# A change to a kernel

A Trainium2 kernel in raw Bass. Each change is traced through the code before it is run; then its result is given, and at the end why.

## The inputs

From the reference program:

~~~python
kernel_name = 'mk_lm_tower_d1_tok_ids1024_r4_bd1f98'
~~~

The reference program's inputs, by name, type and shape:

~~~text
x: int32 [32, 128]
L0_tok_emb0: float32 [5000, 256]
L0_tok_emb1: float32 [5000, 64]
L0_tok_emb2: float32 [40000, 16]
L0_tok_emb3: float32 [217735, 4]
L0_tok_proj0: float32 [256, 256]
L0_tok_proj1: float32 [256, 64]
L0_tok_proj2: float32 [256, 16]
L0_tok_proj3: float32 [256, 4]
L0_attn_W_kqv: float32 [256, 768]
L0_attn_b_kqv: float32 [768]
L0_attn_W_proj: float32 [256, 256]
L0_attn_b_proj: float32 [256]
L0_attn_slopes: float32 [16]
L0_ffn_gate_weight: float32 [32, 256]
L0_ffn_gate_up_proj: float32 [32, 384, 256]
L0_ffn_down_proj: float32 [32, 256, 192]
~~~

## The kernel

This version passes the check below. Parts that the changes do not touch are left out, as marked.

~~~python
import concourse.bass as bass
from concourse import mybir
from contextlib import ExitStack
def kernel_body(
    nc: bass.Bass,
    tokens: bass.AP,
    emb0: bass.AP,
    emb1: bass.AP,
    emb2: bass.AP,
    emb3: bass.AP,
    proj0: bass.AP,
    proj1: bass.AP,
    proj2: bass.AP,
    proj3: bass.AP,
    w_kqv: bass.AP,
    b_kqv: bass.AP,
    w_proj: bass.AP,
    b_proj: bass.AP,
    slopes: bass.AP,
    gate_weight: bass.AP,
    gate_up_proj: bass.AP,
    down_proj: bass.AP,
    out: bass.AP,
):
    fp32, bf16, i32 = mybir.dt.float32, mybir.dt.bfloat16, mybir.dt.int32
    ALU = mybir.AluOpType
    ACT = mybir.ActivationFunctionType
    AX = mybir.AxisListType
    P = 128
    NB, S = tokens.shape
    DM = emb0.shape[1]
    KC = DM // P
    NTOK = NB * S
    EMBS = [emb0, emb1, emb2, emb3]
    PROJS = [proj0, proj1, proj2, proj3]
    WIDTHS = [e.shape[1] for e in EMBS]
    STARTS = [sum(WIDTHS[:n]) for n in range(4)]
    FIRST_ID = [sum(e.shape[0] for e in EMBS[:n]) for n in range(4)]
    EW = sum(WIDTHS)
    ER = EW - KC * P
    H = slopes.shape[0]
    D = DM // H
    NC = 4
    HC = H // NC
    PAIRS = P // (2 * D)
    NE, F2, _ = gate_up_proj.shape
    F = F2 // 2
    F1 = F - P
    CAP = 256
    CC = CAP // P
    XW = DM + NE
    NEG = 1e30
    BIG = float(1 << 24)
    EPS = 1e-5
    QSCALE = -float(D) ** -0.5
    def head_of(c, j):
        return (j // 2) * 2 * PAIRS + 2 * c + j % 2
    xrow = nc.dram_tensor("xrow", (NTOK + CAP, XW), fp32).ap()
    counts_dram = nc.dram_tensor("counts_dram", (NB, NE, S), bf16).ap()
    ctx = ExitStack()
    with ctx:
        def sb(name, shape, dt=fp32):
            return ctx.enter_context(nc.sbuf_tensor(name, shape, dt))
        def pb(name, shape, dt=fp32):
            return ctx.enter_context(nc.psum_tensor(name, shape, dt))
        def sem(name):
            return ctx.enter_context(nc.semaphore(name))
# ... lines 68 to 76 left out
        minus_half = sb("minus_half", [P, 1])
# ... lines 78 to 101 left out
        wproj = sb("wproj", [P, KC, DM])
# ... lines 103 to 106 left out
        h_all = sb("h_all", [P, NB, DM])
        hb = sb("hb", [P, 2, DM])
        st1 = sb("st1", [P, 2, 6])
        mv1 = sb("mv1", [P, 2, 2])
        ve1 = sb("ve1", [P, 2, 1])
        rs1 = sb("rs1", [P, 2, 1])
# ... lines 113 to 122 left out
        yT = sb("yT", [P, 2, DM])
        h1 = sb("h1", [P, 2, DM])
        st2 = sb("st2", [P, 2, 6])
        mv2 = sb("mv2", [P, 2, 2])
        ve2 = sb("ve2", [P, 2, 1])
        rs2 = sb("rs2", [P, 2, 1])
        xr = sb("xr", [P, 2, XW])
# ... lines 130 to 134 left out
        ex = sb("ex", [P, 2, NE])
        mask = sb("mask", [P, 2, NE], bf16)
        seen = sb("seen", [P, 2, NE], bf16)
        exm = sb("exm", [P, 2, NE])
        esum = sb("esum", [P, 2, 1])
        rsum = sb("rsum", [P, 2, 1])
# ... lines 141 to 150 left out
        before = sb("before", [NB, 2, CAP])
# ... lines 152 to 179 left out
        yT_ps, ln1T_ps = bank[5][:, 0:DM], bank[5][:, 0:DM]
        proj_ps = bank[6][:, 0:DM]
# ... lines 182 to 207 left out
        h_copied = sem("h_copied")
        st1_done = sem("st1_done")
        mv1_done = sem("mv1_done")
        var1_ready = sem("var1_ready")
        rs1_ready = sem("rs1_ready")
        hb_ready = sem("hb_ready")
# ... lines 214 to 228 left out
        y_ready = sem("y_ready")
        yT_done = sem("yT_done")
        yT_copied = sem("yT_copied")
        proj_done = sem("proj_done")
        h1_ready = sem("h1_ready")
        st2_done = sem("st2_done")
        mv2_done = sem("mv2_done")
        var2_ready = sem("var2_ready")
        rs2_ready = sem("rs2_ready")
# ... lines 238 to 241 left out
        logit_copied = sem("logit_copied")
# ... lines 243 to 247 left out
        ex_ready = sem("ex_ready")
        exm_ready = sem("exm_ready")
        rsum_ready = sem("rsum_ready")
        row_ready = sem("row_ready")
        cnt_done = sem("cnt_done")
        cnt_copied = sem("cnt_copied")
        h1_out = [sem(f"h1_out{n}") for n in range(2)]
        row_out = [sem(f"row_out{n}") for n in range(2)]
# ... lines 256 to 286 left out
        AHEAD, BEHIND = 3, 3
        FULL_LO, FULL_HI = BEHIND + 1, NB - AHEAD - 1
        def steps(eng, step):
            for i in range(-AHEAD, FULL_LO):
                step(i, i % 2, lambda lag, i=i: 0 <= i + lag < NB)
            with eng.Fori(FULL_LO // 2, FULL_HI // 2) as t:
                for par in range(2):
                    step(2 * t + par, par, lambda lag: True)
            for i in range(FULL_HI, NB + BEHIND):
                step(i, i % 2, lambda lag, i=i: 0 <= i + lag < NB)
        def known(v):
            return isinstance(v, int)
        def wait(eng, s, v):
            if not known(v) or v > 0:
                eng.wait_ge(s, v)
        @block.sync
        def _(sp):
# ... lines 304 to 310 left out
            sp.dma_start(wkqv[:], w_kqv.rearrange("(c p) n -> p c n", p=P)).then_inc(weights_in, 16)
            sp.dma_start(wproj[:], w_proj.rearrange("(c p) n -> p c n", p=P)).then_inc(weights_in, 16)
            sp.dma_start(vbias[:], b_kqv[2 * DM:3 * DM].partition_broadcast(P)).then_inc(weights_in, 16)
            sp.dma_start(pbias[:], b_proj.partition_broadcast(P)).then_inc(weights_in, 16)
            sp.wait_ge(zeros_ready, 1)
            sp.dma_start(xrow[NTOK:NTOK + CAP, :].rearrange("(c p) w -> p c w", p=P), zeros[:]).then_inc(spare_out, 16)
            sp.dma_start(out[NTOK:NTOK + CAP, :].rearrange("(c p) w -> p c w", p=P),
                         zeros[:, :, 0:DM]).then_inc(spare_out, 16)
            def step(i, par, has):
                if has(-1):
                    b, p = i - 1, 1 - par
                    wait(sp, h1_ready, b + 1)
                    sp.dma_start(out[bass.ds(b * S, S), :], h1[:, p, :]).then_inc(h1_out[p], 16)
                if has(-2):
                    b, p = i - 2, par
                    wait(sp, row_ready, b + 1)
                    sp.dma_start(xrow[bass.ds(b * S, S), :], xr[:, p, :]).then_inc(row_out[p], 16)
                if has(-3):
                    b, p = i - 3, 1 - par
                    wait(sp, cnt_copied, b + 1)
                    sp.dma_start(counts_dram[bass.ds(b, 1), :, :].rearrange("b e s -> e (b s)"),
                                 cnt[:, p, :]).then_inc(cnt_out[p], 16)
            steps(sp, step)
# ... lines 334 to 338 left out
            def load(e, p, t):
                if not (known(e) and e < 2):
                    wait(sp, guT_done, e - 1)
                    wait(sp, dnT_done, e - 1)
                rows = gate_up_proj[bass.ds(e, 1), :, :].rearrange("e (a f) h -> f (e a) h", a=2)
                sp.dma_start(gu[:, p, 0:3:2, :], rows[0:P, :, :]).then_inc(gu_in[p], 16)
                for a in range(2):
                    sp.dma_start(gu[a * F1:(a + 1) * F1, p, 1, :], rows[P:F, a, :]).then_inc(gu_in[p], 16)
                sp.dma_start(dn[:, p, :, :], down_proj[bass.ds(e, 1), :, :].rearrange("e (c p) f -> p (e c) f", p=P)
                             ).then_inc(dn_in[p], 16)
# ... lines 349 to 356 left out
        def _(pool):
            nc.gpsimd.memset(ident[:], 0.0).then_inc(pool_step, 1)
            nc.gpsimd.memset(upper_f[:], 1.0).then_inc(pool_step, 1)
            nc.gpsimd.memset(minus_half[:], -0.5)
            nc.gpsimd.iota(rel_i[:], pattern=[[1, S]], base=0, channel_multiplier=-1)
# ... lines 362 to 364 left out
            nc.gpsimd.iota(slotp_i[:], pattern=[[P, CC]], base=0, channel_multiplier=1)
            pool.wait_ge(pool_step, 2)
            nc.gpsimd.affine_select(out=ident[:], in_=ident[:], compare_op=ALU.not_equal, fill=1.0, base=0,
                                    pattern=[[-1, P]], channel_multiplier=1)
            nc.gpsimd.affine_select(out=upper_f[:], in_=upper_f[:], compare_op=ALU.is_ge, fill=0.0, base=0,
                                    pattern=[[1, P]], channel_multiplier=-1).then_inc(pool_const, 1)
            def prepare_gather(b, p, t):
                wait(pool, embT_done, b - 1)
                wait(pool, gathered[p], 64 * t)
                nc.gpsimd.tensor_copy(idx[:, p, :], ids_all[:, bass.ds(b, 1), :].rearrange("p b n -> p (b n)")
                                      ).then_inc(idx_copied, 1)
                nc.gpsimd.memset(emb[:, p, :], 0.0).then_inc(emb_clear, 1)
                wait(pool, emb_clear, b + 1)
                wait(pool, idx_copied, b + 1)
            def gather(p):
                for n in range(4):
                    nc.gpsimd.indirect_dma_start(
                        out=emb[:, p, STARTS[n]:STARTS[n] + WIDTHS[n]], out_offset=None, in_=EMBS[n],
                        in_offset=bass.IndirectOffsetOnAxis(ap=idx[:, p, n:n + 1], axis=0),
                        bounds_check=EMBS[n].shape[0] - 1, oob_is_err=False).then_inc(gathered[p], 16)
            def step(i, par, has, t):
                if has(-1):
                    b, p = i - 1, 1 - par
                    wait(pool, var2_ready, b + 1)
                    nc.gpsimd.tensor_tensor(rs2[:, p, :], ve2[:, p, :], minus_half[:], ALU.pow).then_inc(rs2_ready, 1)
                if has(2):
                    b, p = i + 2, par
                    wait(pool, var1_ready, b + 1)
                    nc.gpsimd.tensor_tensor(rs1[:, p, :], ve1[:, p, :], minus_half[:], ALU.pow).then_inc(rs1_ready, 1)
                if has(3):
                    prepare_gather(i + 3, 1 - par, t(3))
                if has(0):
                    b, p = i, par
                    wait(pool, h1_ready, b - 1)
                    nc.gpsimd.tensor_tensor(hb[:, p, :], h_all[:, bass.ds(b, 1), :].rearrange("p b n -> p (b n)"),
                                            pbias[:], ALU.add).then_inc(hb_ready, 1)
                if has(3):
                    gather(1 - par)
            pool.wait_ge(ids_ready, 1)
            pool.wait_ge(weights_in, 64)
            for i in range(-AHEAD, FULL_LO):
                step(i, i % 2, lambda lag, i=i: 0 <= i + lag < NB, lambda lag, i=i: (i + lag) // 2)
            with pool.Fori(FULL_LO // 2, FULL_HI // 2) as t:
                for par in range(2):
                    step(2 * t + par, par, lambda lag: True, lambda lag: t + (par + lag) // 2)
            for i in range(FULL_HI, NB + BEHIND):
                step(i, i % 2, lambda lag, i=i: 0 <= i + lag < NB, lambda lag, i=i: (i + lag) // 2)
            pool.wait_ge(spare_out, 32)
            for n in range(2):
                pool.wait_ge(row_out[n], 16 * NB // 2)
                pool.wait_ge(h1_out[n], 16 * NB // 2)
            def fetch(e, p, t):
                wait(pool, rows_ready, e + 1)
                wait(pool, xg_in[p], 16 * CC * t)
                wait(pool, xgT_done, e - 1)
                wait(pool, wcol_ready, e - 1)
                nc.gpsimd.tensor_copy(gidx[:, p, :], rows_all[:, bass.ds(e, 1), :].rearrange("p e c -> p (e c)")
                                      ).then_inc(gidx_copied, 1)
                pool.wait_ge(spare_out, 32)
                wait(pool, gidx_copied, e + 1)
                for c in range(CC):
                    nc.gpsimd.indirect_dma_start(
                        out=xg[:, p, c, :], out_offset=None, in_=xrow,
                        in_offset=bass.IndirectOffsetOnAxis(ap=gidx[:, p, c:c + 1], axis=0),
                        bounds_check=NTOK + CAP - 1, oob_is_err=False).then_inc(xg_in[p], 16)
            def add(e, p, t):
                if known(e) and e == 0:
                    pass
                else:
                    wait(pool, added[1 - p], 16 * CC * (t + p))
                nc.gpsimd.tensor_copy(sidx[:, p, :], rows_all[:, bass.ds(e, 1), :].rearrange("p e c -> p (e c)")
                                      ).then_inc(sidx_copied, 1)
                pool.wait_ge(spare_out, 32)
                wait(pool, eo_ready, e + 1)
                wait(pool, sidx_copied, e + 1)
                for c in range(CC):
                    nc.gpsimd.indirect_dma_start(
                        out=out, out_offset=bass.IndirectOffsetOnAxis(ap=sidx[:, p, c:c + 1], axis=0),
                        in_=eo[:, p, c, :], in_offset=None, bounds_check=NTOK + CAP - 1, oob_is_err=True,
                        compute_op=ALU.add).then_inc(added[p], 16)
            fetch(0, 0, 0)
            fetch(1, 1, 0)
# ... lines 447 to 453 left out
        def _(act):
            def exps(i, p, c):
                wait(act, min_ready, NC * i + c + 1)
                for j in range(HC):
                    last = nc.scalar.activation(sc[:, p, c, j, :], sc[:, p, c, j, :], ACT.Exp,
                                                bias=mn[:, p, c, j:j + 1], scale=-1.0)
                last.then_inc(prob_ready, 1)
            def probT_copy(i, c):
                wait(act, probT_done, NC * i + c + 1)
                wait(act, pv_done, NC * i + c - 1)
                nc.scalar.copy(pT[:, c % 2, :, :], probT_ps[c % 2][:].rearrange("p (j s) -> p j s", j=HC)
                               ).then_inc(probT_copied, 1)
            def step(i, par, has):
                if has(2):
                    b, p = i + 2, par
                    wait(act, embT_done, b + 1)
                    nc.scalar.copy(embT[:, p, 0:KC * P], embT_ps[:, 0:KC * P])
                    nc.scalar.copy(embT[0:ER, p, KC * P:], embT_ps[0:ER, KC * P:(KC + 1) * P]).then_inc(embT_copied, 1)
                if has(0):
                    exps(i, par, 0)
                if has(-1):
                    b, p = i - 1, 1 - par
                    wait(act, yT_done, b + 1)
                    nc.scalar.copy(yT[:, p, :], yT_ps).then_inc(yT_copied, 1)
                if has(2):
                    b = i + 2
                    wait(act, h_done, b + 1)
                    nc.scalar.copy(h_all[:, bass.ds(b, 1), :].rearrange("p b n -> p (b n)"), h_ps).then_inc(h_copied, 1)
                if has(0):
                    exps(i, par, 1)
                    exps(i, par, 2)
                if has(1):
                    b, p = i + 1, 1 - par
                    wait(act, ln1T_done, b + 1)
                    nc.scalar.copy(ln1T[:, p, :], ln1T_ps).then_inc(ln1T_copied, 1)
                if has(0):
                    probT_copy(i, 0)
                    exps(i, par, 3)
                    probT_copy(i, 1)
                if has(-2):
                    b, p = i - 2, par
                    wait(act, ln2T_done, b + 1)
                    nc.scalar.copy(ln2T[:, p, :], ln2T_ps).then_inc(ln2T_copied, 1)
                if has(0):
                    probT_copy(i, 2)
                    probT_copy(i, 3)
                if has(-2):
                    b, p = i - 2, par
                    wait(act, nmax_ready, b + 1)
                    nc.scalar.activation(ex[:, p, :], logits[:, p, :], ACT.Exp, bias=nmax[:, p, :]).then_inc(ex_ready, 1)
            steps(act, step)
            def weights(e, p):
                wait(act, guT_done, e + 1)
                nc.scalar.copy(guT[:, p, 0, :], guT_ps[0][:, 0:F2])
                wait(act, dnT_done, e + 1)
                nc.scalar.copy(dnT[:, p, 0, :], dnT_ps[:, 0:DM])
                nc.scalar.copy(dnT[0:F1, p, 1, :], dnT_ps[0:F1, DM:2 * DM]).then_inc(wT_copied_act, 1)
                wait(act, xgT_done, e + 1)
                nc.scalar.copy(xgT[:, p, :, :], xgT_ps[:].rearrange("p (c s) -> p c s", c=KC)).then_inc(xgT_copied, 1)
            def silus(e):
                wait(act, gate_done, 3 * e + 2)
                wait(act, hT_ready, e)
                nc.scalar.activation(silu_a[:], gate_ps, ACT.Silu)
                nc.scalar.activation(silu_b[:], mixed_ps[0:F1, :], ACT.Silu).then_inc(silu_ready, 1)
# ... lines 518 to 526 left out
        def _(dve):
            v = nc.vector
            chain = [0]
            def link(ins):
                chain[0] += 1
                ins.then_inc(dve_step, 1)
                dve.wait_ge(dve_step, chain[0])
# ... lines 534 to 556 left out
            link(last)
            v.tensor_tensor(ids_all[:].rearrange("p b n -> p n b"), low[:], shifted[:], ALU.add).then_inc(ids_ready, 1)
            dve.wait_ge(setup_T, 2)
            v.tensor_copy(projT[:], bank[0][:].rearrange("p (c n) -> p c n", c=KC))
# ... lines 561 to 579 left out
            dve.wait_ge(setup_ready, 1)
            def scores(i, p, c):
                n = NC * i + c
                wait(dve, score_done, n + 1)
                if c == 0:
                    wait(dve, pv_done, NC * (i - 1))
                v.tensor_tensor(sc[:, p, c, :, :], score_ps[c % 2][:].rearrange("p (j s) -> p j s", j=HC),
                                bias_neg[:, c, :, :], ALU.add).then_inc(score_read, 1)
                wait(dve, score_read, n + 1)
                v.tensor_reduce(mn[:, p, c, :], sc[:, p, c, :, :], axis=AX.X, op=ALU.min).then_inc(min_ready, 1)
            def variance(st, mv, ve, b, mv_done, var_ready):
                v.bn_aggr(mv, st).then_inc(mv_done, 1)
                wait(dve, mv_done, b + 1)
                v.tensor_scalar(ve, mv[:, 1:2], EPS, None, ALU.add).then_inc(var_ready, 1)
            def step(i, par, has, t):
                if has(-1):
                    b, p = i - 1, 1 - par
                    wait(dve, pv_done, NC * (b + 1))
                    v.reciprocal(rden[:, p, :], y_ps[:, :, D:D + 1].rearrange("p h o -> p (h o)")).then_inc(rden_ready, 1)
                    wait(dve, rden_ready, b + 1)
                    wait(dve, yT_done, b - 1)
                    v.tensor_tensor(y[:, p, :].rearrange("p (h d) -> p h d", h=H), y_ps[:, :, 0:D],
                                    rden[:, p, :].unsqueeze(2).to_broadcast([P, H, D]), ALU.mult).then_inc(y_ready, 1)
                if has(0):
                    scores(i, par, 0)
                    scores(i, par, 1)
                    scores(i, par, 2)
                if has(2):
                    b, p = i + 2, par
                    wait(dve, h_copied, b + 1)
                    v.bn_stats(st1[:, p, :], h_all[:, bass.ds(b, 1), :].rearrange("p b n -> p (b n)")).then_inc(st1_done, 1)
                    wait(dve, st1_done, b + 1)
                if has(0):
                    scores(i, par, 3)
                if has(2):
                    variance(st1[:, p, :], mv1[:, p, :], ve1[:, p, :], b, mv1_done, var1_ready)
                if has(-1):
                    b, p = i - 1, 1 - par
                    wait(dve, proj_done, b + 1)
                    wait(dve, hb_ready, b + 1)
                    wait(dve, h1_out[p], 16 * t(-1))
                    v.tensor_tensor(h1[:, p, :], proj_ps, hb[:, p, :], ALU.add).then_inc(h1_ready, 1)
                    wait(dve, h1_ready, b + 1)
                    v.bn_stats(st2[:, p, :], h1[:, p, :]).then_inc(st2_done, 1)
                    wait(dve, st2_done, b + 1)
                if has(1):
                    b, p = i + 1, 1 - par
                    wait(dve, qk_done, b + 1)
                    wait(dve, score_done, NC * (b - 1))
                    v.tensor_tensor(qT[:, p, :, :], q_ps, qbias[:].unsqueeze(2).to_broadcast([P, KC, S]), ALU.add)
                    v.scalar_tensor_tensor(kT[:, p, :, 0, :], k_ps, even[:],
                                           kbias_even[:].unsqueeze(2).to_broadcast([P, KC, S]), ALU.mult, ALU.add)
                    v.scalar_tensor_tensor(kT[:, p, :, 1, :], k_ps, odd[:],
                                           kbias_odd[:].unsqueeze(2).to_broadcast([P, KC, S]), ALU.mult, ALU.add
                                           ).then_inc(qk_ready, 1)
                if has(-1):
                    b, p = i - 1, 1 - par
                    variance(st2[:, p, :], mv2[:, p, :], ve2[:, p, :], b, mv2_done, var2_ready)
                if has(1):
                    b, p = i + 1, 1 - par
                    wait(dve, v_done, b + 1)
                    wait(dve, pv_done, NC * (b - 1))
                    v.tensor_tensor(vv[:, p, :, 0:D], v_ps.rearrange("p (h d) -> p h d", h=H),
                                    vbias[:].rearrange("p (h d) -> p h d", h=H), ALU.add).then_inc(v_ready, 1)
                if has(2):
                    b, p = i + 2, par
                    wait(dve, rs1_ready, b + 1)
                    wait(dve, ln1T_done, b - 1)
                    v.tensor_scalar(ln1[:, p, :], h_all[:, bass.ds(b, 1), :].rearrange("p b n -> p (b n)"),
                                    mv1[:, p, 0:1], rs1[:, p, :], ALU.subtract, ALU.mult).then_inc(ln1_ready, 1)
                if has(-1):
                    b, p = i - 1, 1 - par
                    wait(dve, rs2_ready, b + 1)
                    wait(dve, row_out[p], 16 * t(-1))
                    v.tensor_scalar(xr[:, p, 0:DM], h1[:, p, :], mv2[:, p, 0:1], rs2[:, p, :],
                                    ALU.subtract, ALU.mult).then_inc(ln2_ready, 1)
                if has(-2):
                    b, p = i - 2, par
                    wait(dve, logit_done, b + 1)
                    v.tensor_copy(logits[:, p, :], logit_ps).then_inc(logit_copied, 1)
                    wait(dve, logit_copied, b + 1)
                if has(-3):
                    b, p = i - 3, 1 - par
                    wait(dve, cnt_done, b + 1)
                    wait(dve, cnt_out[p], 16 * t(-3))
                    v.tensor_scalar(cnt[:, p, :], cnt_ps, float(CAP), None, ALU.min).then_inc(cnt_copied, 1)
                if has(-2):
                    b, p = i - 2, par
                    v.max(top8[:, p, :], logits[:, p, :]).then_inc(top8_ready, 1)
                    wait(dve, top8_ready, b + 1)
                    v.tensor_scalar(nmax[:, p, :], top8[:, p, 0:1], -1.0, None, ALU.mult).then_inc(nmax_ready, 1)
                    v.match_replace(rest[:, p, :], top8[:, p, :], logits[:, p, :], -3e38).then_inc(rest_ready, 1)
                    wait(dve, rest_ready, b + 1)
                    wait(dve, cnt_done, b - 1)
                    v.tensor_tensor(mask[:, p, :], logits[:, p, :], rest[:, p, :], ALU.not_equal).then_inc(mask_ready, 1)
                    wait(dve, mask_ready, b + 1)
                    wait(dve, seen_ready, b)
                    wait(dve, cnt_done, b)
                    v.tensor_tensor(seen[:, p, :], seen[:, 1 - p, :], mask[:, p, :], ALU.add).then_inc(seen_ready, 1)
                    wait(dve, ex_ready, b + 1)
                    v.scalar_tensor_tensor(exm[:, p, :], ex[:, p, :], 1.0, mask[:, p, :], ALU.mult, ALU.mult,
                                           accum_out=esum[:, p, :]).then_inc(exm_ready, 1)
                    wait(dve, exm_ready, b + 1)
                    v.reciprocal(rsum[:, p, :], esum[:, p, :]).then_inc(rsum_ready, 1)
                    wait(dve, rsum_ready, b + 1)
                    v.tensor_scalar(xr[:, p, DM:XW], exm[:, p, :], rsum[:, p, :], None, ALU.mult).then_inc(row_ready, 1)
            for i in range(-AHEAD, FULL_LO):
                step(i, i % 2, lambda lag, i=i: 0 <= i + lag < NB, lambda lag, i=i: (i + lag) // 2)
            with dve.Fori(FULL_LO // 2, FULL_HI // 2) as t:
                for par in range(2):
                    step(2 * t + par, par, lambda lag: True, lambda lag: t + (par + lag) // 2)
            for i in range(FULL_HI, NB + BEHIND):
                step(i, i % 2, lambda lag, i=i: 0 <= i + lag < NB, lambda lag, i=i: (i + lag) // 2)
            dve.wait_ge(cum_in, 32)
            def spread(e, p):
                wait(dve, onehot_ready, e - 1)
                v.tensor_scalar(before[:, p, :], slot_row[:], cum_p[:, bass.ds(e, 1), S - 1:S].rearrange("b e s -> b (e s)"),
                                None, ALU.is_lt).then_inc(before_ready, 1)
                wait(dve, before_ready, e + 1)
                wait(dve, rows_done, e - 1)
                v.scalar_tensor_tensor(onehot[:, p, :], slot_row[:],
                                       cum[:, bass.ds(e, 1), S - 1:S].rearrange("b e s -> b (e s)"),
                                       before[:, p, :], ALU.is_lt, ALU.subtract).then_inc(onehot_ready, 1)
            cumrow_ps = eo_ps[:, 0:CC * S].rearrange("p (c s) -> p c s", c=CC)
            base_ps = eo_ps[:, CC * S:CC * S + 2 * CC].rearrange("p (c k) -> p c k", c=CC)
            def number(e, p):
                wait(dve, rows_done, e + 1)
                for c in range(CC):
                    v.tensor_scalar(le[:, p, c, :], cumrow_ps[:, c, :], slotp[:, c:c + 1], None, ALU.is_le, ALU.add,
                                    accum_out=nle[:, p, c:c + 1])
                v.tensor_tensor(t_a[:, p, :], base_ps[:, :, 1], spare[:], ALU.mult).then_inc(row_a, 1)
                wait(dve, row_a, e + 1)
                v.tensor_tensor(t_b[:, p, :], spare[:], t_a[:, p, :], ALU.subtract).then_inc(row_b, 1)
                v.tensor_tensor(t_c[:, p, :], base_ps[:, :, 0], nle[:, p, :], ALU.add).then_inc(row_c, 1)
                wait(dve, row_b, e + 1)
                wait(dve, row_c, e + 1)
                v.tensor_tensor(rows_all[:, bass.ds(e, 1), :].rearrange("p e c -> p (e c)"), t_b[:, p, :], t_c[:, p, :],
                                ALU.add).then_inc(rows_ready, 1)
            def weights(e, p):
                wait(dve, guT_done, e + 1)
                v.tensor_copy(guT[:, p, 1, :], guT_ps[1][:, 0:F2]).then_inc(wT_copied_dve, 1)
            def take_weights(e, p, t):
                wait(dve, xg_in[p], 16 * CC * (t + 1))
                wait(dve, eo_ready, e - 1)
                v.tensor_copy(wcol[:, p, :], xg[:, p, :, bass.ds(e + DM, 1)].rearrange("p c o -> p (c o)")
                              ).then_inc(wcol_ready, 1)
            def gates(e):
                wait(dve, silu_ready, e + 1)
                wait(dve, gate_done, 3 * e + 3)
                wait(dve, eo_done, e)
                v.tensor_tensor(hT_a[:], silu_a[:], up_ps, ALU.mult)
                v.tensor_tensor(hT_b[:], silu_b[:], mixed_ps[F1:P, :], ALU.mult).then_inc(hT_ready, 1)
            def weigh(e, p, t):
                wait(dve, eo_done, e + 1)
                wait(dve, wcol_ready, e + 1)
                wait(dve, added[p], 16 * CC * t)
                for c in range(CC):
                    last = v.tensor_scalar(eo[:, p, c, :], eo_ps[:, c * DM:(c + 1) * DM], wcol[:, p, c:c + 1], None,
                                           ALU.mult)
                last.then_inc(eo_ready, 1)
# ... lines 740 to 745 left out
            def expert(e, p, t, ids, more):
                if ids:
                    spread(e + 2, p)
                gates(e)
                if ids:
                    number(e + 2, p)
                if more:
                    weights(e + 1, 1 - p)
                    take_weights(e + 1, 1 - p, t + p)
                weigh(e, p, t)
# ... lines 756 to 761 left out
        def _(pe):
# ... lines 763 to 775 left out
            def transposed(dst, src, done):
                for c in range(KC):
                    last = tr(dst[:, c * P:(c + 1) * P], src[:, c * P:(c + 1) * P], ident[:])
                last.then_inc(done, 1)
            def score(i, p, c):
                n = NC * i + c
                if c == 0:
                    wait(pe, qk_ready, i + 1)
                wait(pe, score_read, n - 1)
                if c == 1:
                    wait(pe, v_ready, i + 1)
                rows = slice(2 * D * c, 2 * D * (c + 1))
                for r in range(KC):
                    last = mm(score_ps[c % 2][:, r * 2 * S:(r + 1) * 2 * S], qT[rows, p, r, :],
                              kT[rows, p, r, :, :].rearrange("p a s -> p (a s)"), start=True, stop=True)
                last.then_inc(score_done, 1)
            def probT(i, p, c):
                n = NC * i + c
                wait(pe, prob_ready, n + 1)
                wait(pe, probT_copied, n - 1)
                for j in range(HC):
                    last = tr(probT_ps[c % 2][:, j * S:(j + 1) * S], sc[:, p, c, j, :], ident[:])
                last.then_inc(probT_done, 1)
            def pv(i, p, c):
                if c == 0:
                    wait(pe, v_ready, i + 1)
                    wait(pe, y_ready, i)
                wait(pe, probT_copied, NC * i + c + 1)
                for j in range(HC):
                    n = head_of(c, j)
                    last = mm(y_ps[:, n, :], pT[:, c % 2, j, :], vv[:, p, n, :], start=True, stop=True)
                last.then_inc(pv_done, 1)
            def step(i, par, has, t):
                if has(0):
                    score(i, par, 0)
                if has(2):
                    b, p = i + 2, par
                    wait(pe, gathered[p], 64 * (t(2) + 1))
                    wait(pe, ln2T_copied, b - 4)
                    for c in range(KC):
                        tr(embT_ps[:, c * P:(c + 1) * P], emb[:, p, c * P:(c + 1) * P], ident[:])
                    tr(embT_ps[0:ER, KC * P:(KC + 1) * P], emb[:, p, KC * P:EW], ident[:]).then_inc(embT_done, 1)
                if has(0):
                    score(i, par, 1)
                if has(-1):
                    b, p = i - 1, 1 - par
                    wait(pe, y_ready, b + 1)
                    transposed(yT_ps, y[:, p, :], yT_done)
                if has(0):
                    score(i, par, 2)
                if has(2):
                    b, p = i + 2, par
                    wait(pe, embT_copied, b + 1)
                    wait(pe, h_copied, b)
                    for c in range(KC):
                        mm(h_ps, embT[:, p, c * P:(c + 1) * P], projT[:, c, :], start=(c == 0), stop=False)
                    mm(h_ps, embT[0:ER, p, KC * P:(KC + 1) * P], projT_r[:], start=False, stop=True).then_inc(h_done, 1)
                if has(0):
                    score(i, par, 3)
                if has(-1):
                    b, p = i - 1, 1 - par
                    wait(pe, yT_copied, b + 1)
                    wait(pe, h1_ready, b)
                    wait(pe, logit_copied, b - 1)
                    wait(pe, cnt_copied, b - 2)
                    for c in range(KC):
                        last = mm(proj_ps, yT[:, p, c * P:(c + 1) * P], wproj[:, c, :], start=(c == 0), stop=(c == KC - 1))
                    last.then_inc(proj_done, 1)
                if has(1):
                    b, p = i + 1, 1 - par
                    wait(pe, ln1_ready, b + 1)
                    transposed(ln1T_ps, ln1[:, p, :], ln1T_done)
                if has(0):
                    probT(i, par, 0)
                if has(1):
                    b, p = i + 1, 1 - par
                    wait(pe, ln1T_copied, b + 1)
                    wait(pe, score_read, NC * b - 1)
                    for n, w, off in ((0, wq, 0), (1, wkqv, 0)):
                        for r in range(KC):
                            o = (n * KC + r) * S
                            for c in range(KC):
                                last = mm(bank[0][:, o:o + S], w[:, c, off + r * P:off + (r + 1) * P],
                                          ln1T[:, p, c * P:(c + 1) * P], start=(c == 0), stop=(c == KC - 1))
                    last.then_inc(qk_done, 1)
                if has(0):
                    probT(i, par, 1)
                    pv(i, par, 0)
                if has(1):
                    b, p = i + 1, 1 - par
                    wait(pe, score_read, NC * b)
                    for c in range(KC):
                        last = mm(v_ps, ln1T[:, p, c * P:(c + 1) * P], wkqv[:, c, 2 * DM:3 * DM],
                                  start=(c == 0), stop=(c == KC - 1))
                    last.then_inc(v_done, 1)
                if has(0):
                    probT(i, par, 2)
                    pv(i, par, 1)
                if has(-2):
                    b, p = i - 2, par
                    wait(pe, ln2_ready, b + 1)
                    wait(pe, h_copied, NB if known(b) and b + 5 > NB else b + 5)
                    transposed(ln2T_ps, xr[:, p, 0:DM], ln2T_done)
                if has(0):
                    probT(i, par, 3)
                    pv(i, par, 2)
                if has(-3):
                    b, p = i - 3, 1 - par
                    wait(pe, seen_ready, b + 1)
                    wait(pe, cnt_copied, b)
                    wait(pe, logit_copied, b + 1)
                    wait(pe, h1_ready, min(b + 3, NB) if known(b) else b + 3)
                    mm(cnt_ps, mask[:, p, :], upper[:], start=True, stop=False)
                    mm(cnt_ps, seen[:, 1 - p, :], ones[:], start=False, stop=True).then_inc(cnt_done, 1)
                if has(-2):
                    b, p = i - 2, par
                    wait(pe, ln2T_copied, b + 1)
                    wait(pe, logit_copied, b)
                    wait(pe, cnt_copied, b - 1)
                    wait(pe, h1_ready, min(b + 2, NB) if known(b) else b + 2)
                    for c in range(KC):
                        last = mm(logit_ps, ln2T[:, p, c * P:(c + 1) * P], gateT[:, c, :], start=(c == 0), stop=(c == KC - 1))
                    last.then_inc(logit_done, 1)
                if has(0):
                    pv(i, par, 3)
            for i in range(-AHEAD, FULL_LO):
                step(i, i % 2, lambda lag, i=i: 0 <= i + lag < NB, lambda lag, i=i: (i + lag) // 2)
            with pe.Fori(FULL_LO // 2, FULL_HI // 2) as t:
                for par in range(2):
                    step(2 * t + par, par, lambda lag: True, lambda lag: t + (par + lag) // 2)
            for i in range(FULL_HI, NB + BEHIND):
                step(i, i % 2, lambda lag, i=i: 0 <= i + lag < NB, lambda lag, i=i: (i + lag) // 2)
            pe.wait_ge(cnt_copied, NB)
            pe.wait_ge(cum_in, 32)
            def rows(e, p):
                wait(pe, onehot_ready, e + 1)
                wait(pe, rows_ready, e)
                wait(pe, eo_ready, e - 2)
                for c in range(CC):
                    mm(eo_ps[:, c * S:(c + 1) * S], onehot[:, p, c * P:(c + 1) * P],
                       cum[:, bass.ds(e, 1), :].rearrange("b e s -> b (e s)"), start=True, stop=True)
                for c in range(CC):
                    o = CC * S + 2 * c
                    last = mm(eo_ps[:, o:o + 2], onehot[:, p, c * P:(c + 1) * P], seq_col[:], start=True, stop=True)
                last.then_inc(rows_done, 1)
# ... lines 921 to 933 left out
            def tokensT(e, p, t):
                wait(pe, xg_in[p], 16 * CC * (t + 1))
                for k in range(KC):
                    for c in range(CC):
                        last = tr(xgT_ps[:, k * CAP + c * P:k * CAP + (c + 1) * P], xg[:, p, c, k * P:(k + 1) * P], ident[:])
                last.then_inc(xgT_done, 1)
            def gate_up(e, p):
                wait(pe, wT_copied_act, e + 1)
                wait(pe, wT_copied_dve, e + 1)
                wait(pe, xgT_copied, e + 1)
                for m, dst in enumerate((gate_ps, mixed_ps, up_ps)):
                    for k in range(KC):
                        last = mm(dst, guT[:, p, k, m * P:(m + 1) * P], xgT[:, p, k, :], start=(k == 0), stop=(k == KC - 1))
                    last.then_inc(gate_done, 1)
            def down(e, p):
                wait(pe, hT_ready, e + 1)
                wait(pe, eo_ready, e)
                wait(pe, rows_ready, min(e + 3, NE) if known(e) else e + 3)
                for c in range(CC):
                    cs = slice(c * P, (c + 1) * P)
                    o = eo_ps[:, c * DM:(c + 1) * DM]
                    mm(o, hT_a[:, cs], dnT[:, p, 0, :], start=True, stop=False)
                    last = mm(o, hT_b[:, cs], dnT[0:F1, p, 1, :], start=False, stop=True)
                last.then_inc(eo_done, 1)
# ... lines 958 to 961 left out
            def expert(e, p, t, ids, more):
                gate_up(e, p)
                if ids:
                    rows(e + 2, p)
                if more:
                    weightsT(e + 1, 1 - p, t + p)
                    tokensT(e + 1, 1 - p, t + p)
                down(e, p)
# ... lines 970 to 974 left out
_INS = ['x', 'L0_tok_emb0', 'L0_tok_emb1', 'L0_tok_emb2', 'L0_tok_emb3', 'L0_tok_proj0', 'L0_tok_proj1', 'L0_tok_proj2',
        'L0_tok_proj3', 'L0_attn_W_kqv', 'L0_attn_b_kqv', 'L0_attn_W_proj', 'L0_attn_b_proj', 'L0_attn_slopes',
        'L0_ffn_gate_weight', 'L0_ffn_gate_up_proj', 'L0_ffn_down_proj']
_SPARE = 256
def kernel(**inputs):
# ... lines 980 to 985 left out
    for name in _INS:
        a = _np.ascontiguousarray(inputs[name])
        arrays[f"in_{name}_dram"] = a
        args.append(nc.dram_tensor(f"in_{name}_dram", a.shape, _mybir.dt.from_np(a.dtype), kind="ExternalInput").ap())
    nb, s = inputs['x'].shape
    dm = inputs['L0_tok_emb0'].shape[1]
    args.append(nc.dram_tensor("out_0_dram", (nb * s + _SPARE, dm), _mybir.dt.float32, kind="ExternalOutput").ap())
# ... lines 993 to 996 left out
~~~

## The check

Each version is built for the chip and then run in the instruction-level simulator with its race detector on. The run must end, and the outputs must be finite and agree with the reference within bounds. A version can fail by a data race, a semaphore race, a deadlock, NaN or inf, wrong values, a read of memory that it has not written, or a refusal by the build. The simulator fills memory that was never written with NaN and refuses most reads of bytes that still belong to an earlier tile.

## Change 1, to the kernel above

~~~diff
--- before.py
+++ after.py
@@ -317,14 +317,14 @@
             sp.dma_start(out[NTOK:NTOK + CAP, :].rearrange("(c p) w -> p c w", p=P),
                          zeros[:, :, 0:DM]).then_inc(spare_out, 16)
             def step(i, par, has):
+                if has(-3):
+                    b, p = i - 3, 1 - par
+                    wait(sp, row_ready, b + 1)
+                    sp.dma_start(xrow[bass.ds(b * S, S), :], xr[:, p, :]).then_inc(row_out[p], 16)
                 if has(-1):
                     b, p = i - 1, 1 - par
                     wait(sp, h1_ready, b + 1)
                     sp.dma_start(out[bass.ds(b * S, S), :], h1[:, p, :]).then_inc(h1_out[p], 16)
-                if has(-2):
-                    b, p = i - 2, par
-                    wait(sp, row_ready, b + 1)
-                    sp.dma_start(xrow[bass.ds(b * S, S), :], xr[:, p, :]).then_inc(row_out[p], 16)
                 if has(-3):
                     b, p = i - 3, 1 - par
                     wait(sp, cnt_copied, b + 1)
@@ -383,23 +383,24 @@
                         in_offset=bass.IndirectOffsetOnAxis(ap=idx[:, p, n:n + 1], axis=0),
                         bounds_check=EMBS[n].shape[0] - 1, oob_is_err=False).then_inc(gathered[p], 16)
             def step(i, par, has, t):
-                if has(-1):
-                    b, p = i - 1, 1 - par
-                    wait(pool, var2_ready, b + 1)
-                    nc.gpsimd.tensor_tensor(rs2[:, p, :], ve2[:, p, :], minus_half[:], ALU.pow).then_inc(rs2_ready, 1)
-                if has(2):
-                    b, p = i + 2, par
-                    wait(pool, var1_ready, b + 1)
-                    nc.gpsimd.tensor_tensor(rs1[:, p, :], ve1[:, p, :], minus_half[:], ALU.pow).then_inc(rs1_ready, 1)
                 if has(3):
                     prepare_gather(i + 3, 1 - par, t(3))
                 if has(0):
                     b, p = i, par
+                    wait(pool, h_copied, b + 1)
                     wait(pool, h1_ready, b - 1)
                     nc.gpsimd.tensor_tensor(hb[:, p, :], h_all[:, bass.ds(b, 1), :].rearrange("p b n -> p (b n)"),
                                             pbias[:], ALU.add).then_inc(hb_ready, 1)
                 if has(3):
                     gather(1 - par)
+                if has(2):
+                    b, p = i + 2, par
+                    wait(pool, var1_ready, b + 1)
+                    nc.gpsimd.tensor_tensor(rs1[:, p, :], ve1[:, p, :], minus_half[:], ALU.pow).then_inc(rs1_ready, 1)
+                if has(-1):
+                    b, p = i - 1, 1 - par
+                    wait(pool, var2_ready, b + 1)
+                    nc.gpsimd.tensor_tensor(rs2[:, p, :], ve2[:, p, :], minus_half[:], ALU.pow).then_inc(rs2_ready, 1)
             pool.wait_ge(ids_ready, 1)
             pool.wait_ge(weights_in, 64)
             for i in range(-AHEAD, FULL_LO):
@@ -471,16 +472,12 @@
                     nc.scalar.copy(embT[0:ER, p, KC * P:], embT_ps[0:ER, KC * P:(KC + 1) * P]).then_inc(embT_copied, 1)
                 if has(0):
                     exps(i, par, 0)
-                if has(-1):
-                    b, p = i - 1, 1 - par
-                    wait(act, yT_done, b + 1)
-                    nc.scalar.copy(yT[:, p, :], yT_ps).then_inc(yT_copied, 1)
+                    exps(i, par, 1)
                 if has(2):
                     b = i + 2
                     wait(act, h_done, b + 1)
                     nc.scalar.copy(h_all[:, bass.ds(b, 1), :].rearrange("p b n -> p (b n)"), h_ps).then_inc(h_copied, 1)
                 if has(0):
-                    exps(i, par, 1)
                     exps(i, par, 2)
                 if has(1):
                     b, p = i + 1, 1 - par
@@ -489,13 +486,18 @@
                 if has(0):
                     probT_copy(i, 0)
                     exps(i, par, 3)
+                if has(-1):
+                    b, p = i - 1, 1 - par
+                    wait(act, yT_done, b + 1)
+                    nc.scalar.copy(yT[:, p, :], yT_ps).then_inc(yT_copied, 1)
+                if has(0):
                     probT_copy(i, 1)
+                    probT_copy(i, 2)
                 if has(-2):
                     b, p = i - 2, par
                     wait(act, ln2T_done, b + 1)
                     nc.scalar.copy(ln2T[:, p, :], ln2T_ps).then_inc(ln2T_copied, 1)
                 if has(0):
-                    probT_copy(i, 2)
                     probT_copy(i, 3)
                 if has(-2):
                     b, p = i - 2, par
@@ -592,6 +594,25 @@
                 wait(dve, mv_done, b + 1)
                 v.tensor_scalar(ve, mv[:, 1:2], EPS, None, ALU.add).then_inc(var_ready, 1)
             def step(i, par, has, t):
+                if has(0):
+                    scores(i, par, 0)
+                if has(-3):
+                    b, p = i - 3, 1 - par
+                    wait(dve, ex_ready, b + 1)
+                    v.scalar_tensor_tensor(exm[:, p, :], ex[:, p, :], 1.0, mask[:, p, :], ALU.mult, ALU.mult,
+                                           accum_out=esum[:, p, :]).then_inc(exm_ready, 1)
+                    wait(dve, exm_ready, b + 1)
+                    v.reciprocal(rsum[:, p, :], esum[:, p, :]).then_inc(rsum_ready, 1)
+                    wait(dve, rsum_ready, b + 1)
+                    v.tensor_scalar(xr[:, p, DM:XW], exm[:, p, :], rsum[:, p, :], None, ALU.mult).then_inc(row_ready, 1)
+                if has(0):
+                    scores(i, par, 1)
+                    scores(i, par, 2)
+                if has(2):
+                    b, p = i + 2, par
+                    wait(dve, h_copied, b + 1)
+                    v.bn_stats(st1[:, p, :], h_all[:, bass.ds(b, 1), :].rearrange("p b n -> p (b n)")).then_inc(st1_done, 1)
+                    wait(dve, st1_done, b + 1)
                 if has(-1):
                     b, p = i - 1, 1 - par
                     wait(dve, pv_done, NC * (b + 1))
@@ -601,27 +622,9 @@
                     v.tensor_tensor(y[:, p, :].rearrange("p (h d) -> p h d", h=H), y_ps[:, :, 0:D],
                                     rden[:, p, :].unsqueeze(2).to_broadcast([P, H, D]), ALU.mult).then_inc(y_ready, 1)
                 if has(0):
-                    scores(i, par, 0)
-                    scores(i, par, 1)
-                    scores(i, par, 2)
-                if has(2):
-                    b, p = i + 2, par
-                    wait(dve, h_copied, b + 1)
-                    v.bn_stats(st1[:, p, :], h_all[:, bass.ds(b, 1), :].rearrange("p b n -> p (b n)")).then_inc(st1_done, 1)
-                    wait(dve, st1_done, b + 1)
-                if has(0):
                     scores(i, par, 3)
                 if has(2):
                     variance(st1[:, p, :], mv1[:, p, :], ve1[:, p, :], b, mv1_done, var1_ready)
-                if has(-1):
-                    b, p = i - 1, 1 - par
-                    wait(dve, proj_done, b + 1)
-                    wait(dve, hb_ready, b + 1)
-                    wait(dve, h1_out[p], 16 * t(-1))
-                    v.tensor_tensor(h1[:, p, :], proj_ps, hb[:, p, :], ALU.add).then_inc(h1_ready, 1)
-                    wait(dve, h1_ready, b + 1)
-                    v.bn_stats(st2[:, p, :], h1[:, p, :]).then_inc(st2_done, 1)
-                    wait(dve, st2_done, b + 1)
                 if has(1):
                     b, p = i + 1, 1 - par
                     wait(dve, qk_done, b + 1)
@@ -634,7 +637,13 @@
                                            ).then_inc(qk_ready, 1)
                 if has(-1):
                     b, p = i - 1, 1 - par
-                    variance(st2[:, p, :], mv2[:, p, :], ve2[:, p, :], b, mv2_done, var2_ready)
+                    wait(dve, proj_done, b + 1)
+                    wait(dve, hb_ready, b + 1)
+                    wait(dve, h1_out[p], 16 * t(-1))
+                    v.tensor_tensor(h1[:, p, :], proj_ps, hb[:, p, :], ALU.add).then_inc(h1_ready, 1)
+                    wait(dve, h1_ready, b + 1)
+                    v.bn_stats(st2[:, p, :], h1[:, p, :]).then_inc(st2_done, 1)
+                    wait(dve, st2_done, b + 1)
                 if has(1):
                     b, p = i + 1, 1 - par
                     wait(dve, v_done, b + 1)
@@ -647,6 +656,9 @@
                     wait(dve, ln1T_done, b - 1)
                     v.tensor_scalar(ln1[:, p, :], h_all[:, bass.ds(b, 1), :].rearrange("p b n -> p (b n)"),
                                     mv1[:, p, 0:1], rs1[:, p, :], ALU.subtract, ALU.mult).then_inc(ln1_ready, 1)
+                if has(-1):
+                    b, p = i - 1, 1 - par
+                    variance(st2[:, p, :], mv2[:, p, :], ve2[:, p, :], b, mv2_done, var2_ready)
                 if has(-1):
                     b, p = i - 1, 1 - par
                     wait(dve, rs2_ready, b + 1)
@@ -676,13 +688,6 @@
                     wait(dve, seen_ready, b)
                     wait(dve, cnt_done, b)
                     v.tensor_tensor(seen[:, p, :], seen[:, 1 - p, :], mask[:, p, :], ALU.add).then_inc(seen_ready, 1)
-                    wait(dve, ex_ready, b + 1)
-                    v.scalar_tensor_tensor(exm[:, p, :], ex[:, p, :], 1.0, mask[:, p, :], ALU.mult, ALU.mult,
-                                           accum_out=esum[:, p, :]).then_inc(exm_ready, 1)
-                    wait(dve, exm_ready, b + 1)
-                    v.reciprocal(rsum[:, p, :], esum[:, p, :]).then_inc(rsum_ready, 1)
-                    wait(dve, rsum_ready, b + 1)
-                    v.tensor_scalar(xr[:, p, DM:XW], exm[:, p, :], rsum[:, p, :], None, ALU.mult).then_inc(row_ready, 1)
             for i in range(-AHEAD, FULL_LO):
                 step(i, i % 2, lambda lag, i=i: 0 <= i + lag < NB, lambda lag, i=i: (i + lag) // 2)
             with dve.Fori(FULL_LO // 2, FULL_HI // 2) as t:
@@ -811,6 +816,7 @@
                 if has(2):
                     b, p = i + 2, par
                     wait(pe, gathered[p], 64 * (t(2) + 1))
+                    wait(pe, h_copied, b)
                     wait(pe, ln2T_copied, b - 4)
                     for c in range(KC):
                         tr(embT_ps[:, c * P:(c + 1) * P], emb[:, p, c * P:(c + 1) * P], ident[:])
@@ -818,32 +824,23 @@
                 if has(0):
                     score(i, par, 1)
                 if has(-1):
-                    b, p = i - 1, 1 - par
-                    wait(pe, y_ready, b + 1)
-                    transposed(yT_ps, y[:, p, :], yT_done)
+                    pv(i - 1, 1 - par, 2)
                 if has(0):
                     score(i, par, 2)
                 if has(2):
                     b, p = i + 2, par
                     wait(pe, embT_copied, b + 1)
-                    wait(pe, h_copied, b)
                     for c in range(KC):
                         mm(h_ps, embT[:, p, c * P:(c + 1) * P], projT[:, c, :], start=(c == 0), stop=False)
                     mm(h_ps, embT[0:ER, p, KC * P:(KC + 1) * P], projT_r[:], start=False, stop=True).then_inc(h_done, 1)
+                if has(-1):
+                    pv(i - 1, 1 - par, 3)
                 if has(0):
                     score(i, par, 3)
-                if has(-1):
-                    b, p = i - 1, 1 - par
-                    wait(pe, yT_copied, b + 1)
-                    wait(pe, h1_ready, b)
-                    wait(pe, logit_copied, b - 1)
-                    wait(pe, cnt_copied, b - 2)
-                    for c in range(KC):
-                        last = mm(proj_ps, yT[:, p, c * P:(c + 1) * P], wproj[:, c, :], start=(c == 0), stop=(c == KC - 1))
-                    last.then_inc(proj_done, 1)
                 if has(1):
                     b, p = i + 1, 1 - par
                     wait(pe, ln1_ready, b + 1)
+                    wait(pe, yT_copied, b - 2)
                     transposed(ln1T_ps, ln1[:, p, :], ln1T_done)
                 if has(0):
                     probT(i, par, 0)
@@ -858,8 +855,22 @@
                                 last = mm(bank[0][:, o:o + S], w[:, c, off + r * P:off + (r + 1) * P],
                                           ln1T[:, p, c * P:(c + 1) * P], start=(c == 0), stop=(c == KC - 1))
                     last.then_inc(qk_done, 1)
+                if has(-1):
+                    b, p = i - 1, 1 - par
+                    wait(pe, y_ready, b + 1)
+                    transposed(yT_ps, y[:, p, :], yT_done)
                 if has(0):
                     probT(i, par, 1)
+                if has(-1):
+                    b, p = i - 1, 1 - par
+                    wait(pe, yT_copied, b + 1)
+                    wait(pe, h1_ready, b)
+                    wait(pe, logit_copied, b - 1)
+                    wait(pe, cnt_copied, b - 2)
+                    for c in range(KC):
+                        last = mm(proj_ps, yT[:, p, c * P:(c + 1) * P], wproj[:, c, :], start=(c == 0), stop=(c == KC - 1))
+                    last.then_inc(proj_done, 1)
+                if has(0):
                     pv(i, par, 0)
                 if has(1):
                     b, p = i + 1, 1 - par
@@ -878,7 +889,6 @@
                     transposed(ln2T_ps, xr[:, p, 0:DM], ln2T_done)
                 if has(0):
                     probT(i, par, 3)
-                    pv(i, par, 2)
                 if has(-3):
                     b, p = i - 3, 1 - par
                     wait(pe, seen_ready, b + 1)
@@ -896,8 +906,6 @@
                     for c in range(KC):
                         last = mm(logit_ps, ln2T[:, p, c * P:(c + 1) * P], gateT[:, c, :], start=(c == 0), stop=(c == KC - 1))
                     last.then_inc(logit_done, 1)
-                if has(0):
-                    pv(i, par, 3)
             for i in range(-AHEAD, FULL_LO):
                 step(i, i % 2, lambda lag, i=i: 0 <= i + lag < NB, lambda lag, i=i: (i + lag) // 2)
             with pe.Fori(FULL_LO // 2, FULL_HI // 2) as t:
~~~

### Trace

1. The hunks, in diff order.
   - sp `step`: the `xrow` store moves from lag -2 to lag -3 and goes first (`xr`, `row_ready`, `row_out`).
   - Pool `step`: the order becomes prepare, `hb`, gather, `rs1`, `rs2`, and `hb` gains `wait(pool, h_copied, b + 1)`.
   - Act: `exps(i, par, 1)` goes earlier, the `yT` copy goes after `exps` 3, and `probT_copy(i, 2)` goes before the `ln2T` copy.
   - DVE: the `exm`/`rsum`/row block becomes lag -3 after `scores` 0. The `y` block moves between `bn_stats` of lag 2 and `scores` 3. The `h1` block and second `variance` go later.
   - PE: `pv` 2 and 3 become lag -1. The `yT` transposes and `proj` go later. `h_copied` is awaited before the `embT` transposes, and the `ln1T` transposes gain `wait(pe, yT_copied, b - 2)`. Bank 5 and bank 6 are concerned.

2. sp row store. At step i it stores batch b = i-3 from `xr[:, 1 - par]`. DVE now raises `row_ready` for batch i-3 near the top of step i. Does the next `xr` writer overtake the store? The ln2 write of batch i-1 uses the same slot and waits `row_out[p]` for `16 * t(-1)`, with t = (i-1)//2. At i = 5 that is 32: batches 0 and 2 have been stored, and batch 2 is i-3. At i = 3 it is 16, batch 0. The store waits only on `row_ready`, which DVE raises before it reaches ln2, so there is no cycle. The last step, i = NB+2, stores batch NB-1, and Pool's closing counts still hold.

3. Pool. `hb` of batch i waits `h_copied` i+1, which Act made in step i-2, and `h1_ready` i-1, which covers batch i-2, the previous reader of that slot. `prepare_gather` of batch i+3 waits `embT_done` i+2, met by PE's step i-1. `rs1` waits `var1_ready` i+3 and `rs2` waits `var2_ready` i. DVE raises these in that order, and the count arithmetic is consistent.

4. Act against PE. `probT_copy(i, 0)` waits `pv_done` 4i-1, meaning `pv(i-1, 2)`, which PE now issues after `score(i, 1)`. Its `pT` slot 0 is therefore free. Copy 1 waits 4i, `pv(i-1, 3)`. Copy 2 waits 4i+1, `pv(i, 0)`, which PE issues before `probT(i, 2)`. Copy 3 waits 4i+2, `pv(i, 1)`, issued before `probT(i, 3)`. Act's new order asks for nothing that PE issues later than PE's own need of Act.

5. Bank 5. Can `ln1T` of batch i+1 land on an uncopied `yT`? The last `yT` is batch i-2, and b - 2 = i-1 copies covers batches 0 to i-2. Can `yT` of i-1 land on `ln1T`? PE passes `wait(pe, ln1T_copied, b + 1)` before qk, and qk is ahead of the `yT` transposes. At i = NB no `ln1T` exists, and `proj` of the previous step already waited `yT_copied`. These two waits keep the bank ordered.

6. Bank 6 and `y_ps`. `proj` of i-1 waits `h1_ready` i-1, `logit_copied` i-2 (batches to i-3) and `cnt_copied` i-3 (batches to i-4). Those are the last writers of step i-1. The count and logit matmuls still wait `h1_ready` i. `pv(i, 0)` comes after `wait(pe, y_ready, b + 1)` of batch i-1, so `y_ps` has been read. `vv` for batch i+1 waits `pv_done` 4i, which covers the moved `pv(i-1, 3)`.

7. Moved DVE row block. At step i it uses `ex`, `mask` and `esum` in slot 1-par for batch i-3, written in step i-1. `mask[:, p]` is rewritten only at step i+1 for batch i-1, after this block has waited `exm_ready`. `logits` and `nmax` slots are rewritten after DVE has seen `ex_ready`. Nothing here is exposed.

8. Moved DVE `y` block. It begins `b, p = i - 1, 1 - par`. After it come `scores` 3 and then
   `if has(2): variance(st1[:, p, :], mv1[:, p, :], ve1[:, p, :], b, mv1_done, var1_ready)`.
   That line sets no `b` or `p` of its own. Before the change, the most recent assignment was `b, p = i + 2, par` in the `bn_stats` block, because only `if has(0): scores(i, par, 3)` stood between. Which values does it get now? `scores` has its own `p`, so it rebinds nothing in `step`. Whenever both `has(-1)` and `has(2)` hold, `variance` gets b = i-1 and p = 1-par.

9. First trips. At i = -2, -1, 0 `has(-1)` is false, so batches 0, 1, 2 use p = 0, 1, 0 and b = 0, 1, 2, which is right; `mv1_done` reaches 3. At i = 1, par = 1, `bn_stats` writes `st1[:, 1]` for batch 3. The `y` block sets b = 0, p = 0. `variance` issues `bn_aggr(mv1[:, 0], st1[:, 0])`, then `wait(dve, mv_done, b + 1)` is `mv1_done >= 1`, already met at 3. The next instruction reads `mv[:, 1:2]`, that is `mv1[:, 0, 1:2]`, which `bn_aggr` has just been told to write.

10. Does DVE's queue order close that read? The Trainium skill's Vector engine page states that the engine's drain does not make a same-engine read after write safe and that a semaphore or an intervening operation removes the stale read. No instruction stands between, and the only wait is for 1 where 4 is needed. The pair is unordered. A middle trip in the loop, i = 6, is the same: b = 5, wait 6, while the count before this `bn_aggr` is already 8.

11. Values as well. At i = 1 `ve1[:, 1]` and `mv1[:, 1]` keep batch 1's statistics. Pool sees `var1_ready` 4 and computes `rs1[:, 1]` from them, and `ln1` of batch 3 is normalised with batch 1's mean and deviation. Later batches continue to use old statistics, finite but wrong. The count of increments is unchanged, so nothing stalls.

12. Second `variance`. It sits directly under its own `b, p = i - 1, 1 - par`, and the `h1` and `vv` blocks assign their own as well. The defect stays with the first call.

13. Weighing. The waits elsewhere hold and no cycle appears. The stale `b` and `p` give two faults: an unordered `bn_aggr` write and `tensor_scalar` read of `mv1` at step 1, and wrong layer-norm statistics from batch 3. The race is met during the run, on every schedule, before any output can be compared. The forecast is a data race, with wrong values behind it.

Verdict before the run: it fails with a data race (chance of passing: 3 in 100).

### Result

The version failed with a data race.

~~~text
RaceCondition: Single-core race (core 0)
READ(mv1) without proper synchronization with prior op WRITE(mv1) which is DVE instruction #108, but this READ is only synchronized with DVE instructions through #106.
Prior Instruction I-1435 : DVE BNStatsAggregate out=[dt.float32@mv1_set:[[4, 128], [1, 2]]] in=[dt.float32@st1_set:[[12, 128], [1, 6]]]  update:S[mv1_done]++1
Current Instruction I-1437 : DVE TensorScalarPtr wait:S[mv1_done]>=1 out=[dt.float32@ve1_set:[[2, 128], [1, 1]]] in=[dt.float32@mv1_set+1:[[4, 128], [1, 1]], 0.00001] op0=AluOpType.add reverse0=False op1=AluOpType.bypass reverse1=False apply_transpose=False is_tensor_scalar_addr=False is_scalar_tensor_tensor=False is_tensor_tensor_scan=False negate_second_output=False  update:S[var1_ready]++1
~~~

## Trying a fix

Steps 8 to 10 found this fault. I-1435 is the `bn_aggr` into `mv1`, and I-1437 reads `mv1` after waiting `mv1_done>=1`, the stale batch 0 count. The moved `y` block leaves `b, p = i - 1, 1 - par`; the first `variance` needs `i + 2, par`.

~~~diff
--- before.py
+++ after.py
@@ -625,4 +625,5 @@
                     scores(i, par, 3)
                 if has(2):
+                    b, p = i + 2, par
                     variance(st1[:, p, :], mv1[:, p, :], ve1[:, p, :], b, mv1_done, var1_ready)
                 if has(1):
~~~

At i = 1 the call gets batch 3 and slot 1, so the read waits for `mv1_done` 4, and `ve1`, `rs1` and `ln1` use that batch's statistics. No instruction or increment is added. Every other moved block with its own batch binds `b` and `p` itself or passes explicit arguments. The remaining risk is an order or bank hazard among the moved PE and Act blocks that this race hid; the printed waits appear to cover them, so a pass is likely. Chance of passing: 90 in 100.

The patched version passed the check.

The run confirms the one-line rebinding: the patched version ends without a race and its outputs agree, in the simulator only, as it was not run on a chip. The line cures the fault. It restores slot and batch count, adds no instruction or wait, and gives up none of the reordering. The moved blocks passed together; no run tested a hunk alone. The printed code shows no second place to mend.

## Why change 1 failed

The deciding rule is from the Trainium skill's Vector engine page: the drain does not make a same-engine read after write safe. Before the change, the `bn_stats` block's `b, p = i + 2, par` still held at the call, so each `bn_aggr` was followed by a wait for its own increment. A chip would be harmed too: the code gives batch 3 batch 1's mean and deviation (not run). The reported read itself could do no harm at i = 1, because `bn_aggr` there writes batch 2's statistics again from an unchanged `st1[:, 0]`; at i = 2 it puts batch 3's statistics over batch 1's in `mv1[:, 1]`, and a stale read would give a wrong `ve1`.

The trace in hindsight. Step 8 decided it by asking which `b` and `p` reach the first `variance`; step 9 gave the slot, the count of 3 and the wait of 1; the slot and the wait match the message, which does not print the count. Recounted, step 10's middle trip holds as well, since `NB` is 32, large enough for the loop to reach i = 6: the wait there is 6 with 8 increments already made. Step 7 needs a correction in one item: `esum` is not written in step i-1 but by the moved block itself, through `accum_out=esum[:, p, :]`, and the block's own `exm_ready` wait orders its read, so that step's conclusion stands.

The result settles step 10's question about queue order. Step 11's stale statistics were not reached by the failing run; the patched version lacks that fault, since the same assignment restores the slot. Its pass also fits the closures of steps 2 to 7 in the simulator, though the bank definitions of `embT_ps` and `ln2T_ps` are left out.

To carry over. When blocks in a step function are reordered, check for each block that does not assign its own `b` and `p` which assignment now comes last before it, and recompute its slot and its wait count from those values.
